# A change to a kernel

A Trainium2 kernel in Tile for eight cores. Each change is traced through the code before it is run; then its result is given, and at the end why.

## The inputs

From the reference program:

~~~python
kernel_name = 'mk_adaln_d1_jaxref_r4_b8a0bd'
~~~

The reference program's inputs, by name, type and shape, before any split over the cores:

~~~text
L0_attn_hidden_states: bfloat16 [32, 512, 256]
L0_attn_Wq: bfloat16 [256, 256]
L0_attn_bq: bfloat16 [256]
L0_attn_Wk: bfloat16 [256, 256]
L0_attn_bk: bfloat16 [256]
L0_attn_Wv: bfloat16 [256, 256]
L0_attn_bv: bfloat16 [256]
L0_attn_Wo: bfloat16 [256, 256]
L0_attn_bo: bfloat16 [256]
L0_attn_rel_bias: bfloat16 [32, 16]
L0_ffn_w_gate: bfloat16 [704, 256]
L0_ffn_w_up: bfloat16 [704, 256]
L0_ffn_w_down: bfloat16 [256, 704]
L0_c: bfloat16 [32, 256]
L0_wmod: bfloat16 [256, 1536]
~~~

## The kernel

This version passes the check below. Parts that the changes do not touch are left out, as marked.

~~~python
from contextlib import ExitStack
import ml_dtypes
import numpy as np
import concourse.bass as bass
import concourse.tile as tile
from concourse import mybir
F32 = mybir.dt.float32
F16 = mybir.dt.float16
BF16 = mybir.dt.bfloat16
I32 = mybir.dt.int32
U16 = mybir.dt.uint16
ALU = mybir.AluOpType
ACTF = mybir.ActivationFunctionType
AX = mybir.AxisListType
S = 512
D = 256
NH = 16
HD = 16
FI = 704
NB = 4
TT = 4
IB = FI // 16
NG = 16
NGU = FI // 8
NDN = D // 8
SLOT = 4 * NGU + 6 * NDN
BTW = 160
SHIFT = 3.0
WIN = 40.0
PENV = 2.0
ATT = 10.0
HALVES = ()
def input_shard_spec():
    ax = ("core_a", "core_b", "hbm")
    return {
        "L0_attn_hidden_states": (ax, None, None),
        "L0_c": (ax, None),
        "L0_ffn_w_gate": (ax, None),
        "L0_ffn_w_up": (ax, None),
        "L0_ffn_w_down": (ax, None),
    }
def _buckets(rp):
    rp = np.maximum(rp, 0)
    rf = np.maximum(rp, 1).astype(np.float32)
    large = 16 + (np.log(rf / np.float32(16)) / np.float32(np.log(4.0)) * np.float32(16)).astype(np.int32)
    return np.where(rp < 16, rp, np.minimum(large, 31))
def _constants():
    onehot = np.zeros((32, 192), np.float32)
    onehot[_buckets(np.arange(192) - 63), np.arange(192)] = 1.0
    lj = np.zeros((32, NG, NG), np.float32)
    for j in range(NG - 1):
        for i in range(NG):
            if j == 14:
                if i <= 11:
                    lj[31, j, i] = 1.0
            elif j < i:
                lj[0, j, i] = 1.0
            elif j > i + 2:
                lj[31, j, i] = 1.0
    c32 = np.concatenate([onehot, lj.reshape(32, NG * NG)], 1)
    ident = np.eye(128, dtype=np.float32)
    flip = np.concatenate([np.eye(32, dtype=np.float32)[::-1]] * 4, 0)
    c128 = np.concatenate([ident, flip], 1)
    ind = np.zeros((2, 17, 512), np.float32)
    for j in range(NG):
        ind[:, j, 32 * j : 32 * j + 32] = 1.0
    ind[0, 16] = 0.25
    ind[1, 16] = 1.0
    auq = np.zeros((NG, NH, 32), np.float32)
    sel = np.zeros((NH, NH, 32), np.float32)
    for j in range(NG):
        auq[j, :, 16 + min(j, 14)] = 1.0
    for h in range(NH):
        sel[h, h, 31] = 1.0
    auk = np.zeros((1, NH, 32), np.float32)
    auk[0, :, 31] = 1.0
    nmask = np.array([[0.0], [-1.0]], np.float32)
    bf = ml_dtypes.bfloat16
    return (
        c32.astype(bf),
        c128.astype(bf),
        ind.astype(bf),
        auq.reshape(NG, 512).astype(bf),
        sel.reshape(NH, 512).astype(bf),
        auk.reshape(1, 512).astype(bf),
        nmask,
    )
class _Buf:
    def __init__(self, kind):
        self.kind, self.slot, self.left, self.t = kind, None, 0, None
class _Plan:
    TICK, COLS = 3.4133, 3060
    def __init__(self, slots, filler):
        self.ops, self.last_w, self.readers, self.slots, self.filler = [], {}, {}, slots, filler
    def op(self, alts, t, r=(), w=(), lat=0.0, mode=None, xfer=None):
        o = {"alts": [a if len(a) == 4 else a + (0.0,) for a in alts], "t": t, "deps": set(), "lat": lat, "mode": mode, "xfer": xfer, "i": len(self.ops), "bufs": [], "done": None}
        for k in r:
            o["deps"].update(self.last_w.get(k, ()))
        for k in w:
            o["deps"].update(self.last_w.get(k, ()))
            o["deps"].update(self.readers.get(k, ()))
        for k in r:
            self.readers.setdefault(k, []).append(o["i"])
        for k in w:
            self.last_w[k] = [o["i"]]
            self.readers[k] = []
        for k in list(r) + list(w):
            b = k[0] if isinstance(k, tuple) else k
            if isinstance(b, _Buf) and b not in o["bufs"]:
                o["bufs"].append(b)
                b.left += 1
        self.ops.append(o)
        return o
    def run(self):
        ops = self.ops
        free = {k: [(0.0, i) for i in range(n)] for k, n in self.slots.items()}
        eng = {}
        users = [[] for _ in ops]
        need = [0] * len(ops)
        for o in ops:
            o["deps"].discard(o["i"])
            need[o["i"]] = len(o["deps"])
            for d in o["deps"]:
                users[d].append(o["i"])
            for e, *_ in o["alts"]:
                eng.setdefault(e, 0.0)
        ready = {o["i"] for o in ops if not need[o["i"]]}
        pe_mode = None
        seq = []
        seq_all = []
        fill = []
        now = 0.0
        dma = 0.0
        cols = {}
        self.fills = 0
        def cyc(t):
            k = int(t / self.TICK)
            if cols.get(k - 1, 0) < self.COLS:
                return 1 / 1200.0
            return 1 / 1950.0 if cols.get(k - 2, 0) >= self.COLS else 1 / 2400.0
        def pe_time(a, t):
            c = cyc(t)
            fixed, par, ns = a
            return fixed + sum(max(0.026, n * c + 0.0025) for n in ns) / par, sum(ns) * (1.0 if par == 1 else 0.0625)
        def count(t, d, n):
            while n > 0:
                k = int(t / self.TICK)
                e = (k + 1) * self.TICK
                if t + d <= e + 1e-9:
                    cols[k] = cols.get(k, 0) + n
                    return
                m = n * (e - t) / d
                cols[k] = cols.get(k, 0) + m
                n -= m
                d -= e - t
                t = e + 1e-9
        def when(o, e):
            t = 0.0
            for d in o["deps"]:
                p = ops[d]
                t = max(t, p["done"] + p["lat"] + (0.07 if p["eng"] == e else 0.16))
            return t
        while len(seq) < len(ops):
            nxt = 1e18
            moved = False
            for e in eng:
                if eng[e] > now + 1e-9:
                    nxt = min(nxt, eng[e])
                    continue
                best = None
                for i in ready:
                    o = ops[i]
                    alt = [a for a in o["alts"] if a[0] == e]
                    if not alt:
                        continue
                    if "at" not in o:
                        o["at"] = {a[0]: when(o, a[0]) for a in o["alts"]}
                    st = o["at"][e]
                    if st > now + 1e-9:
                        nxt = min(nxt, st)
                        continue
                    if len(o["alts"]) > 1 and any(
                        max(eng[a[0]], now, o["at"][a[0]]) + a[1] + a[3] < now + alt[0][1] + alt[0][3] - 1e-9 for a in o["alts"] if a[0] != e
                    ):
                        continue
                    ok = True
                    want = {}
                    for b in o["bufs"]:
                        if b.slot is None:
                            want[b.kind] = want.get(b.kind, 0) + 1
                    for k, n in want.items():
                        av = [f for f in free[k] if f[0] <= now + 1e-9]
                        if len(av) < n:
                            ok = False
                            if len(free[k]) >= n:
                                nxt = min(nxt, sorted(f[0] for f in free[k])[n - 1])
                    if not ok:
                        continue
                    if best is None or (o["t"], i) < (best[0]["t"], best[0]["i"]):
                        best = (o, alt[0])
                if best is None:
                    if e == "T" and now > 3.0:
                        k = int(now / self.TICK)
                        fk = next((q for q in self.filler[0] if any(f[0] <= now + 1e-9 for f in free[q])), None)
                        if fk and cols.get(k, 0) < self.COLS * 1.08 and len(seq) < len(ops):
                            free[fk].sort()
                            sl = free[fk].pop(0)[1]
                            d = 0.003 + 512 * cyc(now) + (0.11 if pe_mode else 0.0)
                            pe_mode = None
                            count(now, d, 512)
                            eng[e] = now + d
                            free[fk].append((now, sl))
                            fill.append((len(seq), fk, sl))
                            seq_all.append((None, lambda fk=fk, sl=sl: self.filler[1](fk, sl)))
                            self.fills += 1
                            nxt = min(nxt, eng[e])
                    continue
                o, a = best
                for b in o["bufs"]:
                    if b.slot is None:
                        free[b.kind].sort()
                        b.slot = free[b.kind].pop(0)[1]
                dur = a[1]
                if e == "T":
                    dur, n = pe_time(a[1], now)
                    if o["mode"] != pe_mode:
                        dur += 0.11
                    pe_mode = o["mode"]
                    count(now, dur, n)
                o["eng"], o["start"], o["done"] = e, now, now + dur
                eng[e] = now + dur
                if o["xfer"] is not None:
# ... lines 233 to 255 left out
def kernel(tc, ins, outs):
# ... lines 257 to 259 left out
    V, G, A, T, SY = nc.vector, nc.gpsimd, nc.scalar, nc.tensor, nc.sync
# ... lines 261 to 297 left out
    def v_(n, m=1.0):
        return 0.065 + n * 0.00104 / m
    def a_(n, ap=0):
        return 0.055 + n * 0.000833 + 0.093 * ap
    def g_(n):
        return 0.1 + n * 0.0022
    def p_(*ns):
        return (0.0, 1, ns)
    def one(e, d, f):
        return [(e, d, f)]
    with ExitStack() as es:
        cst = es.enter_context(tc.sbuf_pool(name="cst", bufs=1))
        dr = es.enter_context(tc.tile_pool(name="dr", bufs=1, space=bass.MemoryType.DRAM))
        psp = es.enter_context(tc.psum_pool(name="psp", bufs=1))
        def ctile(shape, dt, name):
            return cst.tile(shape, dt, name=name)
        real = {}
        for k, (n, shape, dt, ps) in kinds.items():
            real[k] = [(psp if ps else cst).tile(shape, dt, name=f"{k}_{i}") for i in range(n)]
        def R(b):
            return real[b.kind][b.slot]
# ... lines 319 to 322 left out
        def recip16(o, i):
            with nc.allow_low_precision(reason="the scaled hidden values are rounded to FP16 anyway"):
                V.reciprocal(o, i)
        def fill(k, i):
            T.matmul(real[k][i][:, 0:S], lhsT=zer[:, 0:128], rhs=zer[:], start=True, stop=True)
        def PG(b, dt, shape):
            ap = R(b)[0 : shape[0]]
            if dt == F16:
                ap = ap.bitcast(F16)
            n = int(np.prod(shape[1:]))
            ap = ap[:, 0:n]
            if len(shape) == 3:
                ap = ap.rearrange("p (a b) -> p a b", a=shape[1])
            elif len(shape) == 4:
                ap = ap.rearrange("p (a b c) -> p a b c", a=shape[1], b=shape[2])
            return ap
        def dma(e, t, o, i, w, r=(), kb=64):
            eng = {"SP": SY, "A": A, "G": G}[e]
            op(one(e, 0.06, lambda: eng.dma_start(out=o(), in_=i())), t, r=r, w=w, xfer=kb / 330.0)
# ... lines 342 to 361 left out
        def ld(e, t, dst, src, key, kb=64, r=()):
            dma(e, t, lambda: dst, lambda: src, [key], r=r, kb=kb)
        def xload(b, t):
            ld("SP", t, x_sb[b][:], x_in[b].rearrange("(t p) d -> p t d", p=128), f"x{b}", 256)
# ... lines 366 to 410 left out
        def f():
            pt = PG(b1, F16, [128, 2, NB])
            for c in range(2):
                T.transpose(pt[:, c, :], sil[:, 128 * c : 128 * c + 128], ident_h[0:NB, 0:NB])
# ... lines 415 to 417 left out
        def f():
            pt = PG(b2_, F32, [128, 4, NB])
            for k in range(4):
                for c in range(2):
                    T.matmul(pt[:, k, :], lhsT=wmod[:, c, 128 * k : 128 * k + 128], rhs=silT[:, c, :], start=c == 0, stop=c == 1)
        op(one("T", p_(*[4] * 8), f), 0, ["silT", "wmodT"], [b2_])
        def f():
            pt = PG(b2_, F32, [128, 4, NB])
            V.tensor_copy(modT[:, 0:2, :], pt[:, 0:2, :])
            V.tensor_scalar(modT[:, 2:4, :], pt[:, 2:4, :], 1.0, None, ALU.add)
# ... lines 428 to 444 left out
        trow_d = dr.tile([16, 192], BF16, name="trow_d")
# ... lines 446 to 453 left out
        def f():
            V.tensor_scalar(trow_b[:], PG(b3_, F32, [16, 192]), 8.0, None, ALU.mult)
# ... lines 456 to 470 left out
        def f():
            pt = PG(b4_, F32, [16, NG, NH])
            for j in range(NG):
                T.matmul(pt[:, j, :], lhsT=c32[:, 192 + NG * j : 192 + NG * j + NG], rhs=relb[:], start=True, stop=True)
# ... lines 475 to 500 left out
        def f():
            V.tensor_scalar(nsh[:, 0:64], pm[0][:, 64:], -1.0, -SHIFT, ALU.mult, ALU.add)
            V.tensor_scalar(nsh[:, 64:], pm[0][:, 127:128].to_broadcast([16, S - 64]), -1.0, -SHIFT, ALU.mult, ALU.add)
# ... lines 504 to 507 left out
            def f(g=g, b=b):
                T.matmul(PG(b, F32, [128, S]), lhsT=augq[:, 4 * g : 4 * g + 4, :], rhs=indq[:], start=True, stop=False)
                T.matmul(PG(b, F32, [128, S]), lhsT=selq[:, 4 * g : 4 * g + 4, :], rhs=nsh[:], start=False, stop=True)
# ... lines 511 to 516 left out
        mrow_d = dr.tile([NB, 4 * D], F32, name="mrow_d")
        for half in range(2):
            b = _Buf("g")
            def f(half=half, b=b):
                pt = PG(b, F32, [NB, 512])
                for c in range(2):
                    T.matmul(pt, lhsT=silT[:, c, :], rhs=wmod[:, c, 512 + 512 * half : 1024 + 512 * half], start=c == 0, stop=c == 1)
            op(one("T", p_(512, 512), f), 14, ["silT", "wmodR"], [b, (bmr, 2 * half), (bmr, 2 * half + 1)])
            op(
                one("A", a_(512), lambda half=half, b=b: A.activation(mrow()[:, 2 * half : 2 * half + 2, :], PG(b, F32, [NB, 2, D]), ACTF.Copy)),
                14,
                [b],
                [(bmr, 2 * half), (bmr, 2 * half + 1)],
            )
        op(one("V", 0.2, lambda: V.tensor_scalar(mrow()[:, 2, :], mrow()[:, 2, :], 1.0, None, ALU.add)), 14, [], [(bmr, 2)])
        for k in (0, 3):
            gt = lambda k=k: mrow()[:, k, :]
            def f(gt=gt):
                V.tensor_scalar(msg(), gt(), 0.0, 2.0, ALU.is_ge, ALU.mult)
                V.scalar_tensor_tensor(mmg(), gt(), -1.0, gt(), ALU.mult, ALU.max)
                V.tensor_scalar(mmg(), mmg(), 0.25, None, ALU.max)
                V.scalar_tensor_tensor(gt(), msg(), -1.0, mmg(), ALU.add, ALU.mult)
# ... lines 539 to 556 left out
        def f():
            for c in range(2):
                T.matmul(PG(b5_, F32, [2, D]), lhsT=bvT2[:, c, :], rhs=wq_r["Wo"][:, c, :], start=c == 0, stop=c == 1)
# ... lines 560 to 592 left out
            def f(b=b, q=q):
                for c in range(2):
                    T.transpose(PG(b, F16, [128, 2, NGU])[:, c, :], q()[:, 128 * c : 128 * c + 128], ident_h[0:NGU, 0:NGU])
# ... lines 596 to 615 left out
        def f():
            pt = PG(b6_, F16, [128, 6, NDN])
            for c in range(6):
                n = min(128, FI - 128 * c)
                T.transpose(pt[0:n, c, :], q()[:, 128 * c : 128 * c + n], ident_h[0:NDN, 0:NDN])
        op(one("T", p_(*[32] * 6), f), 28, [bq, "ident_h"], [b6_])
        def f():
            pt = PG(b6_, F16, [128, 6 * NDN])
            V.tensor_copy(wmine[:, 4 * NGU : 4 * NGU + 5 * NDN], pt[:, 0 : 5 * NDN])
            V.tensor_copy(wmine[0:64, 4 * NGU + 5 * NDN :], pt[0:64, 5 * NDN :])
        op(one("V", 0.3, f), 28, [b6_], [("wmine", 2)])
        every = [dr.tile([8, 128, TT * D], BF16, name=f"every{b}") for b in range(NB - 1)]
        ev3 = [dr.tile([8, 128, 2 * D], BF16, name="ev30"), ctile([128, 8, 2 * D], BF16, "ev31")]
# ... lines 629 to 637 left out
        def f():
            cc.remote_dma_broadcast_einops(wall[:], wmine[:], remote_sem=cc.sems[0], repeat="R p f -> S p R f")
            cc.wait_inc(cc.sems[0], 16, acquire=[wall[:]])
        op(one("G", 1.2, f), 28, [("wmine", k) for k in range(4)], ["wall"], lat=6.0)
        QT = [[ctile([128, S], F16, f"QT{i}{g}") for g in range(4)] for i in range(2)]
        KT = [[ctile([128, S], F16, f"KT{i}{g}") for g in range(4)] for i in range(2)]
        VA = [[ctile([128, 2, NH, 17], F16, f"VA{i}{t}") for t in range(2)] for i in range(2)]
# ... lines 645 to 664 left out
        def qkv(b):
# ... lines 666 to 702 left out
                def f(c=c, bp=bp):
                    for t in range(TT):
                        T.transpose(PG(bp, F16, [128, S])[:, 128 * t : 128 * t + 128], R(bh[t])[:, 128 * c : 128 * c + 128], ident_h[:])
# ... lines 706 to 728 left out
            for g in range(4):
                tg = t0 + 2 + 5 * g if b else 0.0 + 3 * g
                bp = _Buf("g")
                def f(g=g, bp=bp):
                    pt = PG(bp, F32, [128, S])
                    for c in range(2):
                        T.matmul(pt, lhsT=wkp[:, c, 4 * g : 4 * g + 4, :], rhs=hT(c), start=c == 0, stop=False)
                    T.matmul(pt, lhsT=augk[:, 4 * g : 4 * g + 4, :], rhs=indk[:], start=False, stop=True)
# ... lines 737 to 747 left out
                def f(g=g, bq=bq):
                    for c in range(2):
                        T.matmul(PG(bq, F32, [128, S]), lhsT=wqp[:, c, 4 * g : 4 * g + 4, :], rhs=hT(c), start=c == 0, stop=c == 1)
# ... lines 751 to 757 left out
                if g == 0:
                    for t2 in range(2):
                        bv = _Buf("g")
                        def f(t2=t2, bv=bv):
                            pt = PG(bv, F32, [128, 2, D])
                            for u in range(2):
                                t = 2 * t2 + u
                                for c in range(2):
                                    T.matmul(pt[:, u, :], lhsT=hT(c)[:, 128 * t : 128 * t + 128], rhs=wq_r["Wv"][:, c, :], start=c == 0, stop=c == 1)
# ... lines 767 to 787 left out
                        )
        def attn(b, ctx, half, t0, span):
            i = b % 2
            nq = S if half is None else S // 2
            qa = 0 if half is None else half * nq
            nk = S // nq
            tiles = range(TT) if half is None else range(2 * half, 2 * half + 2)
            nt = len(tiles)
            for g in range(4):
# ... lines 797 to 861 left out
                    def f(hh=hh, g=g, bP=bP, bc=bc):
                        pc = PG(bc, F32, [128, nt, 4 * 17])
                        for n in range(nt):
                            for kb in range(4):
                                T.matmul(
                                    pc[:, n, 17 * hh : 17 * hh + 17],
                                    lhsT=R(bP[kb // nk])[:, hh, nq * (kb % nk) + 128 * n : nq * (kb % nk) + 128 * n + 128],
                                    rhs=VA[i][kb // 2][:, kb % 2, 4 * g + hh, :],
                                    start=kb == 0,
                                    stop=kb == 3,
                                )
# ... lines 873 to 883 left out
                op(
                    one(
                        "V",
                        v_(64 * nt) + 0.06,
                        lambda rc=rc, pcv=pcv, g=g: V.tensor_tensor(
                            R(ctx[g // 2])[:, tiles[0] : tiles[0] + nt, 4 * (g % 2) : 4 * (g % 2) + 4, :],
                            pcv()[:, :, :, 0:16],
                            rc()[:, :, :, None].to_broadcast([128, nt, 4, HD]),
                            ALU.mult,
                        ),
                    ),
                    tg - 200,
                    ck + [br],
                    [(ctx[g // 2], g % 2, t // 2) for t in tiles[::2]],
                )
        def prep(b, t0):
            mb = modB[b]
            bwo, bof, boh, bwd = _Buf("wo"), _Buf("bof"), _Buf("boh"), _Buf("wd")
            tw = t0 - 20
            op(
                one("G", g_(512), lambda: G.tensor_tensor(R(bwo)[:], wq_r["Wo"][:], R(mb)[:, 0:1, :].to_broadcast([128, 2, D]), ALU.mult)),
                tw,
                ["Wo", mb],
                [bwo],
            )
            op(one("V", 0.33, lambda: V.tensor_tensor(R(bof)[:], bo2[:], R(mb)[0:2, 0, :], ALU.mult)), tw, ["bo2", mb], [bof])
            op(one("V", 0.2, lambda: V.tensor_copy(R(boh)[:], R(bof)[:])), tw, [bof], [boh])
            op(
                one("V", 0.33, lambda: V.scalar_tensor_tensor(R(boh)[:], R(boh)[:], nmask[:, 0:1], R(bof)[:], ALU.mult, ALU.add)),
                tw,
                [bof, "nmask"],
                [boh],
            )
            dn = wall[:, :, 4 * NGU :].rearrange("p r (c n) -> p c r n", c=6)
            for c in range(6):
                op(
                    one(
                        "G",
                        g_(256),
                        lambda c=c: G.tensor_tensor(
                            R(bwd)[:, c, :].rearrange("p (r n) -> p r n", r=8), dn[:, c], R(mb)[:, 3, :].rearrange("p (r n) -> p r n", r=8), ALU.mult
                        ),
                    ),
                    t0 - 3 + 2 * c,
                    ["wall", mb],
                    [(bwd, c)],
                )
            return bwo, boh, bwd
        def post(b, t2, ctx, w, t0, last):
            bwo, boh, bwd = w
            mb = modB[b]
            cbb, sbb = (lambda: R(mb)[:, 2, :]), (lambda: R(mb)[:, 1, :])
            if True:
                tp = t0
                bpc, ct = _Buf("g"), _Buf("cT")
                def f():
                    for c in range(2):
                        for u in range(2):
                            T.transpose(PG(bpc, F16, [128, 2, 2, 128])[:, c, u, :], R(ctx[c])[:, 2 * t2 + u], ident_h[:])
                op(one("T", p_(128, 128, 128, 128), f), tp, [(ctx[c], k, t2) for c in range(2) for k in range(2)] + ["ident_h"], [bpc, ct])
                op(one("V", v_(512, 2), lambda: V.tensor_copy(R(ct)[:], PG(bpc, F16, [128, 2, 2, 128]))), tp - 200, [bpc], [ct])
                bp, bx = _Buf("g"), _Buf("x1")
                def f(bp=bp):
                    pt = PG(bp, F32, [128, 2, D])
                    for u in range(2):
                        t = 2 * t2 + u
                        for c in range(2):
                            T.matmul(pt[:, u, :], lhsT=R(ct)[:, c, u, :], rhs=R(bwo)[:, c, :], start=c == 0, stop=False)
                        T.matmul(pt[:, u, :], lhsT=ones2[:], rhs=R(boh)[:], start=False, stop=False)
                        T.matmul(pt[:, u, :], lhsT=ident_b, rhs=x_sb[b][:, t, :], start=False, stop=True)
                op(one("T", p_(*[256] * 8), f), tp, [ct] + [bwo, boh, "ones2"] + ([("x0", 0), ("x0", 1)] if b == 0 else [f"x{b}"]), [bp, bx])
                op(
                    [("A", a_(512), lambda bp=bp, bx=bx: A.activation(R(bx)[:], PG(bp, F32, [128, 2, D]), ACTF.Copy))]
                    + [("V", v_(512), lambda bp=bp, bx=bx: V.tensor_copy(R(bx)[:], PG(bp, F32, [128, 2, D])))],
                    tp - 100,
                    [bp],
                    [bx],
                )
                bst, bmv = _Buf("sm"), _Buf("sm")
                st = lambda bst=bst: R(bst)[:, 0:12].rearrange("p (t s) -> p t s", t=2)
                mv = lambda bmv=bmv: R(bmv)[:, 0:4].rearrange("p (t s) -> p t s", t=2)
                for u in range(2):
                    op(one("V", 0.335, lambda u=u, st=st, bx=bx: V.bn_stats(st()[:, u, :], R(bx)[:, u, :])), tp, [bx], [(bst, u)])
                    op(one("V", 0.075, lambda u=u, st=st, mv=mv: V.bn_aggr(mv()[:, u, :], st()[:, u, :])), tp, [(bst, u)], [(bmv, u)])
                y, by, nm, bm = rstd_of(mv, [(bmv, 0), (bmv, 1)], 2, tp)
                bh, bg = _Buf("h2"), _Buf("mg")
                h2 = lambda bh=bh: R(bh)[:, 0 : 2 * D].rearrange("p (t d) -> p t d", t=2)
                mg = lambda bg=bg: R(bg)[:, 0 : 2 * D].rearrange("p (t d) -> p t d", t=2)
                b2 = lambda r: r()[:, None, :].to_broadcast([128, 2, D])
                for u in range(2):
                    al = []
                    for e, eng, d in (("G", G, 0.53), ("V", V, 0.27)):
                                                al.append(
                            (
                                e,
                                d,
                                lambda u=u, eng=eng, h2=h2, bx=bx, y=y, nm=nm: eng.tensor_scalar(
                                    h2()[:, u, :], R(bx)[:, u, :], y()[:, u : u + 1], nm()[:, u : u + 1], ALU.mult, ALU.add
                                ),
                                PENV if e == "V" and not last else 0.0,
                            )
                        )
                    if last:
                        al.append(
                            (
                                "A",
                                a_(256, 2) + 0.04,
                                lambda u=u, h2=h2, bx=bx, y=y, nm=nm: A.activation(
                                    h2()[:, u, :], R(bx)[:, u, :], ACTF.Identity, scale=y()[:, u : u + 1], bias=nm()[:, u : u + 1]
                                ),
                            )
                        )
                    op(al, tp + 1, [bx, by, bm], [(bh, u)])
                def flex(fn, n, r, w, t, last=last, nv=None):
                    al = [("G", g_(n), lambda: fn(G))]
                    al.append(("V", nv or v_(n), lambda: fn(V), 0.0 if last else PENV))
                    op(al, t, r, w)
                hk = [(bh, 0), (bh, 1)]
                flex(lambda e, h2=h2: e.tensor_tensor(h2(), h2(), b2(cbb), ALU.mult), 512, [mb], hk, tp + 1)
                flex(lambda e, h2=h2: e.tensor_tensor(h2(), h2(), b2(sbb), ALU.add), 512, [mb], hk, tp + 1)
                ba, bs, bi, bq = _Buf("sm"), _Buf("sm"), _Buf("sm"), _Buf("xq")
                am, sc, iv = ((lambda q=q: R(q)[:, 0:32]) for q in (ba, bs, bi))
                f3 = lambda t: t.rearrange("p t (a b) -> p (t a) b", b=16)
                bc = lambda t: t[:, :, None].to_broadcast([128, 32, 16])
                tq = tp + 3
                op(one("V", v_(512), lambda am=am, h2=h2: V.tensor_reduce(am(), f3(h2()), AX.X, ALU.max, apply_absolute_value=True)), tq, hk, [ba])
                op(one("V", 0.1, lambda am=am, sc=sc: V.tensor_scalar(sc(), am(), 1.0 / 6.0, 1e-12, ALU.mult, ALU.max)), tq, [ba], [bs])
                op(one("V", 0.27, lambda iv=iv, sc=sc: V.reciprocal(iv(), sc())), tq, [bs], [bi])
                flex(lambda e, h2=h2, iv=iv: e.tensor_tensor(f3(h2()), f3(h2()), bc(iv()), ALU.mult), 512, [bi], hk, tq)
                op(
                    one("V", v_(512, 2), lambda mg=mg, h2=h2: V.tensor_single_scalar(mg().bitcast(I32), h2().bitcast(I32), 0x7F800000, ALU.bitwise_and)),
                    tq,
                    hk,
                    [bg],
                )
                op(one("V", v_(512, 2), lambda mg=mg: V.tensor_scalar(mg(), mg(), 1.0, 1.5 * 2.0**22, ALU.max, ALU.mult)), tq, [], [bg])
                flex(lambda e, h2=h2, mg=mg: e.tensor_tensor(h2(), h2(), mg(), ALU.add), 512, [bg], hk, tq)
                flex(lambda e, h2=h2, mg=mg: e.tensor_tensor(h2(), h2(), mg(), ALU.subtract), 512, [bg], hk, tq)
                flex(lambda e, h2=h2, sc=sc, bq=bq: e.tensor_tensor(f3(R(bq)[:]), f3(h2()), bc(sc()), ALU.mult), 512, hk + [bs], [bq], tq)
                te = tp + 10
                bp, bxT = _Buf("g"), _Buf("xT")
                def f(bp=bp, bq=bq):
                    for u in range(2):
                        for c in range(2):
                            T.transpose(PG(bp, F16, [128, 2, 2, 128])[:, u, c, :], R(bq)[:, u, 128 * c : 128 * c + 128], ident_h[:])
                op(one("T", p_(128, 128, 128, 128), f), te, [bq, "ident_h"], [bp, bxT])
                op(one("V", v_(512, 2), lambda bp=bp, bxT=bxT: V.tensor_copy(R(bxT)[:], PG(bp, F16, [128, 2, 2, 128]))), te - 20, [bp], [bxT])
                n_hq = 2 * b + t2
                if n_hq < 3:
                    bhq = hqb[n_hq]
                else:
                    bhq = _Buf("hq")
                h4 = lambda bhq=bhq: R(bhq)[:, :, 0:FI].rearrange("p t (j b) -> p t j b", j=16)
                for u in range(2):
                    for qt in range(2):
                        bgu, btg, bta = _Buf("s"), _Buf("tg"), _Buf("ta")
                        tu = te + 1 + 2 * u + qt
                        def f(u=u, qt=qt, bgu=bgu, bxT=bxT):
                            for k in range(2):
                                for c in range(2):
                                    T.matmul(
                                        R(bgu)[:, S * k : S * k + 4 * NGU].rearrange("p (r n) -> p r n", r=4),
                                        lhsT=R(bxT)[:, u, c, :],
                                        rhs=wall[:, 4 * qt : 4 * qt + 4, (2 * k + c) * NGU : (2 * k + c + 1) * NGU],
                                        start=c == 0,
                                        stop=c == 1,
                                    )
                        op(one("T", p_(352, 352, 352, 352), f), tu, [bxT, "wall"], [bgu, btg, bta, (bhq, u, qt)])
                        gv = lambda k, bgu=bgu: R(bgu)[:, S * k : S * k + 4 * NGU]
                        op(
                            one("A", a_(352), lambda btg=btg, gv=gv: A.activation(R(btg)[:], gv(0), ACTF.Tanh, scale=64.0)),
                            tu - 200,
                            [bgu],
                            [btg],
                        )
                        op(
                            one(
                                "V",
                                v_(352),
                                lambda btg=btg, gv=gv, bta=bta: V.scalar_tensor_tensor(R(bta)[:], R(btg)[:], 1.0, gv(0), ALU.add, ALU.mult),
                            ),
                            tu - 200,
                            [btg, bgu],
                            [bta],
                        )
                        op(
                            one(
                                "V",
                                v_(352),
                                lambda u=u, qt=qt, bta=bta, gv=gv, h4=h4: V.tensor_tensor(
                                    h4()[:, u].rearrange("p j b -> p b j")[:, 22 * qt : 22 * qt + 22, :],
                                    R(bta)[:].rearrange("p (b j) -> p b j", j=16),
                                    gv(1).rearrange("p (b j) -> p b j", j=16),
                                    ALU.mult,
                                ),
                            ),
                            tu - 200,
                            [bta, bgu],
                            [(bhq, u, qt)],
                        )
                hk4 = [(bhq, u, half) for u in range(2) for qt in range(2)]
                th_ = te + 6
                bab, bs1, bs2, bs3 = _Buf("ab"), _Buf("sm"), _Buf("sm"), _Buf("sm")
                ab = lambda bab=bab: R(bab)[:]
                hs = lambda q=bs1: R(q)[:].bitcast(F32)[:, 0:64]
                s3 = lambda q, dt: None
                def f(bhq=bhq, bab=bab):
                    V.tensor_single_scalar(
                        R(bab)[:].rearrange("p t j b -> p t (j b)").bitcast(U16), R(bhq)[:, :, 0:FI].bitcast(U16), 0x7FFF, ALU.bitwise_and
                    )
                op(one("V", v_(1408, 4), f), th_, hk4, [bab])
                for n in (8, 4, 2, 1):
                    op(
                        one("V", v_(88 * n, 2), lambda n=n, ab=ab: V.tensor_tensor(ab()[:, :, 0:n, :], ab()[:, :, 0:n, :], ab()[:, :, n : 2 * n, :], ALU.max)),
                        th_,
                        [],
                        [bab],
                    )
                hsv = lambda u, bs1=bs1, bs2=bs2: R((bs1, bs2)[u])[:, 0:IB]
                h16 = lambda k, bs3=bs3: R(bs3)[:].bitcast(F16)[:, 0:128] if k == 0 else None
                bs4 = _Buf("sm")
                hs16 = lambda bs3=bs3: R(bs3)[:].bitcast(F16)[:, 0 : 2 * IB].rearrange("p (t b) -> p t b", t=2)
                hi16 = lambda bs4=bs4: R(bs4)[:].bitcast(F16)[:, 0 : 2 * IB].rearrange("p (t b) -> p t b", t=2)
                for u in range(2):
                    bsu = (bs1, bs2)[u]
                    op(
                        one("V", 0.11, lambda u=u, hsv=hsv, ab=ab: V.tensor_scalar(hsv(u), ab()[:, u, 0, :], 2.0**14 / 6.0, 2.0**-14, ALU.mult, ALU.max)),
                        th_,
                        [bab],
                        [bsu],
                    )
                    op(one("V", 0.1, lambda u=u, hsv=hsv, hs16=hs16: V.tensor_copy(hs16()[:, u, :], hsv(u))), th_, [bsu], [(bs3, u)])
                    op(one("V", 0.35, lambda u=u, hsv=hsv, hi16=hi16: recip16(hi16()[:, u, :], hsv(u))), th_, [bsu], [(bs4, u)])
                bo = lambda t: t[:, :, None, :].to_broadcast([128, 2, 16, IB])
                hu = lambda bhq=bhq: R(bhq)[:, :, 0:FI].bitcast(U16)
                op(one("V", v_(1408, 2), lambda h4=h4, hi16=hi16: V.tensor_tensor(h4(), h4(), bo(hi16()), ALU.mult)), th_, [(bs4, 0), (bs4, 1)], hk4)
                op(one("V", v_(1408, 4), lambda hu=hu: V.tensor_scalar(hu(), hu(), 256.0, None, ALU.add)), th_, [], hk4)
                op(one("V", v_(1408, 4), lambda hu=hu: V.tensor_single_scalar(hu(), hu(), 0xFE00, ALU.bitwise_and)), th_, [], hk4)
                for u in range(2):
                    al = [
                        (e, d, lambda u=u, eng=eng, h4=h4, hs16=hs16: eng.tensor_tensor(h4()[:, u], h4()[:, u], hs16()[:, u, None, :].to_broadcast([128, 16, IB]), ALU.mult), PENV if e == "V" and not last else 0.0)
                        for e, eng, d in (("V", V, v_(704, 2)), ("G", G, g_(704)))
                    ]
                    op(al, th_, [(bs3, u)], [(bhq, u, qt) for qt in range(2)])
                for u in range(2):
                    t = 2 * t2 + u
                    bp, bT, bo_ = _Buf("g"), _Buf("hqT"), _Buf("g")
                    def f(u=u, bp=bp, bhq=bhq):
                        for c in range(6):
                            T.transpose(PG(bp, F16, [128, 6, 128])[:, c, :], R(bhq)[:, u, 128 * c : 128 * c + 128], ident_h[:])
                    op(one("T", p_(*[128] * 6), f), th_ + 1, [(bhq, u, qt) for qt in range(2)] + [bhq, "ident_h"], [bp, bT])
                    op(
                        [("V", v_(768, 2), lambda bp=bp, bT=bT: V.tensor_copy(R(bT)[:], PG(bp, F16, [128, 6, 128])))]
                        + [("A", a_(768), lambda bp=bp, bT=bT: A.activation(R(bT)[:], PG(bp, F16, [128, 6, 128]), ACTF.Copy))],
                        th_ - 200,
                        [bp],
                        [bT],
                    )
                    def f(bT=bT, bo_=bo_):
                        for c in range(6):
                            n = min(128, FI - 128 * c)
                            T.matmul(PG(bo_, F32, [128, D]), lhsT=R(bT)[0:n, c, :], rhs=R(bwd)[0:n, c, :], start=c == 0, stop=c == 5)
                    op(one("T", p_(*[256] * 6), f), th_ + 1, [bT] + [(bwd, c) for c in range(6)], [bo_])
                    op(
                        one(
                            "V",
                            v_(256),
                            lambda u=u, t=t, bo_=bo_, bx=bx: V.scalar_tensor_tensor(
                                (om3[t2][:, u * D : (u + 1) * D] if b == NB - 1 else omine[b][:, t * D : (t + 1) * D]), PG(bo_, F32, [128, D]), 64.0, R(bx)[:, u, :], ALU.mult, ALU.add
                            ),
                        ),
                        th_ - 200,
                        [bo_, bx],
                        [("om", b, t)],
                    )
        def send(b, t2, t0):
            if b < NB - 1:
                def f():
                    cc.remote_dma_broadcast_einops(every[b][:], omine[b][:], remote_sem=cc.sems[1 + b], repeat="R p f -> S R p f")
                    cc.wait_inc(cc.sems[1 + b], 16, acquire=[every[b][:]])
                op(one("G", 1.2, f), t0, [("om", b, t) for t in range(TT)], [("ev", b)], lat=6.0)
                ov = out[:, :, :].rearrange("(r b) (t p) d -> b r p t d", b=NB, p=128)
                for r in range(8):
                    dma("SP", t0, lambda r=r: ov[b, r], lambda r=r: every[b][r].rearrange("p (t d) -> p t d", t=TT), [("out", b, r)], [("ev", b)], 512)
                return
            def f():
                cc.remote_dma_broadcast_einops(
                    ev3[t2][:], om3[t2][:], remote_sem=cc.sems[1 + b + t2], repeat="R p f -> S p R f" if t2 else "R p f -> S R p f"
                )
                cc.wait_inc(cc.sems[1 + b + t2], 16, acquire=[ev3[t2][:]])
            op(one("G", 1.2, f), t0, [("om", b, 2 * t2), ("om", b, 2 * t2 + 1)], [("ev", b, t2)], lat=4.0)
            ov = out[:, :, :].rearrange("(r b) (t p) d -> b r p t d", b=NB, p=128)
            for r in range(8):
                dma(
                    "SP",
                    t0,
                    lambda r=r: ov[b, r][:, 2 * t2 : 2 * t2 + 2],
                    lambda r=r: (ev3[t2][:, r] if t2 else ev3[t2][r]).rearrange("p (t d) -> p t d", t=2),
                    [("out", b, t2, r)],
                    [("ev", b, t2)],
                    128,
                )
        qkv(0)
        for b in range(NB):
            if b + 1 < NB:
                qkv(b + 1)
            ctx = [_Buf("ctx") for c in range(2)]
            w = prep(b, WIN * (b + 1))
            if b in HALVES:
                for half in range(2):
                    attn(b, ctx, half, WIN * b + ATT + 0.5 * WIN * half, 0.5 * WIN)
                    post(b, half, ctx, w, WIN * b + 0.5 * WIN * (half + 1) + 2, b == NB - 1)
            else:
                attn(b, ctx, None, WIN * b + ATT, WIN)
                for t2 in range(2):
                    post(b, t2, ctx, w, WIN * (b + 1) + 6 * t2, b == NB - 1)
            for t2 in range(2):
                if b == NB - 1 or t2 == 1:
                    send(b, t2, WIN * (b + 1) + 20)
        seq = plan.run()
        print("planned end", plan.end)
        with tc.manual_schedule():
            for o, fn in seq:
                fn()
~~~

## The check

Each version is built for the chip and then run in the instruction-level simulator with its race detector on. The run must end, and the outputs must be finite and agree with the reference within bounds. A version can fail by a data race, a semaphore race, a deadlock, NaN or inf, wrong values, a read of memory that it has not written, or a refusal by the build. The simulator fills memory that was never written with NaN and refuses most reads of bytes that still belong to an earlier tile. Tile gives a tile its slot at its first write; tiles of one tag take their slots in the order in which the code first writes them, while other ready work may be reordered; a deadlock over slots is found when the kernel is built.

## Change 1, to the kernel above

~~~diff
--- before.py
+++ after.py
@@ -29,7 +29,7 @@
 WIN = 40.0
 PENV = 2.0
 ATT = 10.0
-HALVES = ()
+HALVES = (0, 1, 2, 3)
 def input_shard_spec():
     ax = ("core_a", "core_b", "hbm")
     return {
@@ -1081,7 +1081,7 @@
                             [bta, bgu],
                             [(bhq, u, qt)],
                         )
-                hk4 = [(bhq, u, half) for u in range(2) for qt in range(2)]
+                hk4 = [(bhq, u, qt) for u in range(2) for qt in range(2)]
                 th_ = te + 6
                 bab, bs1, bs2, bs3 = _Buf("ab"), _Buf("sm"), _Buf("sm"), _Buf("sm")
                 ab = lambda bab=bab: R(bab)[:]
~~~

### Trace

1. Hunk one: `HALVES = (0, 1, 2, 3)` sends every `b` in 0..3 into `if b in HALVES:`, so `attn` and `post` alternate per half. This touches the query span, the `ctx` tiles, the P buffers, the PSUM context tile and the plan's priorities. Hunk two: the keys in `hk4` become `(bhq, u, qt)` in place of `(bhq, u, half)`. No tile, shape, semaphore or pool tag is added.

2. Old keys. `post(b, t2, ctx, w, t0, last)` has no parameter `half`, so the old line read the enclosing `half`. The earlier `for half in range(2)` left it at 1, giving (u,1) twice for each u. The new branch rebinds it to 0 and then 1, so the old text would have missed one quarter. The new list is (0,0),(0,1),(1,0),(1,1).

3. Do those keys have writers? The gate multiply writes `[(bhq, u, qt)]` for u, qt in 0..1, on columns of `22 * qt : 22 * qt + 22`. All four writers are planned before the `bitwise_and` that reads `hk4`. The later multiply, add and mask list `hk4` as written, so they follow each other, and the transposes read the same keys. Dependencies only grow, and all point to earlier ops, so no cycle arises.

4. Numbers for half 0: `nq` = 256, `qa` = 0, `nk` = 2, `tiles` = range(0,2), `nt` = 2. Half 1: `qa` = 256, `tiles` = range(2,4). In P·V, kb = 0..3 selects `bP[0], bP[0], bP[1], bP[1]`, with column starts 256·(kb%2)+128·n: 0, 128, 256, 384. The last end is 512, the same width as a full 512-query row. `VA[i][kb // 2][:, kb % 2]` still walks the four key blocks.

5. PSUM of the context product: `[128, 2, 68]` FP32 is 544 bytes against 1088 before, inside one 2 KiB bank. For each n, the four kb matmuls run consecutively with `start=kb == 0`; a later group's start clears bits, not data (the Trainium skill, PSUM page), so finished groups on other columns keep their sums.

6. Does the score product put different row tiles into one bank? Its lines in `attn` are left out. The printed P layout keeps `hh` as the outer axis and packs two key blocks inside one head's 512 columns, which would keep one head per bank. The write itself is unseen, and so are the bias and band cut by `qa`; nothing is concluded from them.

7. Context coverage. Half 0 writes `R(ctx[g // 2])[:, 0:2, ...]` with key t//2 for t in `tiles[::2]` = {0}, so key 0; half 1 writes rows 2:4 with key 1. `post(b, half, ...)` takes `t2 = half` and reads `2 * t2 + u`: rows 0,1, then 2,3, under keys `(ctx[c], k, t2)`. Over g = 0..3, each (c, k) is written once per half. Reader and writer agree on bytes and keys.

8. Do delayed lambdas pick up the second half's values? `tiles`, `nt`, `nq` and `nk` are locals of each `attn` call, while `bpc` and `ct` are locals of each `post` call. The two calls therefore keep separate bindings.

9. Hidden buffers: `n_hq = 2 * b + t2` gives 0, 1, 2 for the first three posts, in the same order as before, then fresh `_Buf("hq")`. Residual, `omine`/`om3` columns and keys `("om", b, t)` depend on t = 0..3 only. Sends stay after both posts in emission; semaphores are `1 + b` and, for b = 3, 4 and 5. Each use keeps its own index.

10. Could the planner lock over slots? For b = 0, post(0) has priority 22, attention half 1 has 30, and `bwd` runs from 37 to 47. An early post can hold `hqT` while it awaits `bwd`, which may await a `wd` slot from the previous post. That earlier post(b-1,1) has priority WIN·b+2 against WIN·b+22, so it tends to be served first. Slot counts in `kinds` and part of `run` are left out, so this stays a small risk.

11. Forecast: nothing printed breaks. The riskiest new access is the half-wise `ctx` read, closed by `[(ctx[g // 2], g % 2, t // 2) for t in tiles[::2]]`; the key fix closes the hidden-quarter read. The unseen score lines and slot counts leave the remaining doubt, with wrong values or a planner lock behind a pass.

Verdict before the run: it passes the check (chance of passing: 74 in 100).

### Result

The version passed the check.

## Why change 1 passed

A near version read memory that it had not written, or went out of bounds:

~~~text
concourse.bass_interp.WorkerFailure: Worker process crashed during simulation: 1 (exit code 1), 2 (exit code 1), 3 (exit code 1), 4 (exit code 1), 5 (exit code 1), 6 (exit code 1), 7 (exit code 1), 8 (exit code 1)
Worker 1 raised RuntimeError: Attempt to read data for sbuf tensor hq_0_158 (id: 57) accessed memory that's partially uninitialized
(The other workers' errors are in this exception's `raised`, and on stderr.)
~~~

From that version to this one:

~~~diff
--- before.py
+++ after.py
@@ -30,5 +30,5 @@
 PENV = 2.0
 ATT = 10.0
-HALVES = (0,)
+HALVES = (0, 1, 2, 3)
 def input_shard_spec():
     ax = ("core_a", "core_b", "hbm")
@@ -1082,5 +1082,5 @@
                             [(bhq, u, qt)],
                         )
-                hk4 = [(bhq, u, half) for u in range(2) for qt in range(2)]
+                hk4 = [(bhq, u, qt) for u in range(2) for qt in range(2)]
                 th_ = te + 6
                 bab, bs1, bs2, bs3 = _Buf("ab"), _Buf("sm"), _Buf("sm"), _Buf("sm")
~~~

The change could most easily have broken at the hidden-layer tile. The gate multiply writes each quarter under `[(bhq, u, qt)]`, and the abs op, `V.tensor_single_scalar(... R(bhq)[:, :, 0:FI].bitcast(U16), 0x7FFF, ALU.bitwise_and)`, reads all of `0:FI` for both u. The plan takes dependencies from keys, so a reader that names all four is ordered behind the writes of all four quarters.

`hk4 = [(bhq, u, qt) for u in range(2) for qt in range(2)]` names them. `post` has no `half` of its own, so the near version's `(bhq, u, half)` took the enclosing loop's value. With `HALVES = (0,)` the loop runs at b = 0, and during its first `post` half is 0: only (0,0) and (1,0) are named. The qt = 1 columns may then be read before they are written. The message fits: `hq_0_158` is partially uninitialized. It names no instruction, so the abs op as reader is likely, not certain.

In the kernel before the change, `HALVES` is empty and half was left at 1 by an earlier `for half in range(2)`. The keys were (u,1), so no key named the qt = 0 writes; the order in which the plan emitted the quarters is what likely protected it. The deciding rule, that `plan.op` takes dependencies from listed keys alone, comes from the code.

On a chip. No chip run of this version is shown, and a pass in the simulator leaves that open.

The trace in hindsight. The forecast was right. Steps 2 and 3 decided it: they traced `half` to the enclosing loop and matched the four keys to their four writers. Step 9's "for b = 3, 4 and 5" recounts correctly: `1 + b + t2` with b = 3. Step 10's order "tends to be served first" was a tendency, not a proof; the pass settles that the planner does not lock here. Step 6 named the unseen score lines and concluded nothing from them; the pass settles that doubt for the simulator only. Step 2 miscounts where it says that the old text would have missed one quarter: with one value of `half` the old list names only (0, half) and (1, half), so each `post` misses two of the four quarters, as the kernel before the change already did.

To carry over. When a loop that binds a name is added around a call, look for functions that read that name from the enclosing scope, and check that hand-listed dependency keys cover every writer of the bytes read.
